# A change to a kernel

A Trainium2 kernel in raw Bass. Each change is traced through the code before it is run; then its result is given, and at the end why.

## The inputs

From the reference program:

~~~python
kernel_name = 'mk_adaln_ffn_d2_seqx_r4_22bd80'
~~~

The reference program's inputs, by name, type and shape:

~~~text
x: float32 [32, 64, 1024]
itok_B_0_15: int32 [32]
itok_B_3_7: int32 [32]
L0_cond_weights: float32 [16, 64, 64]
L0_ffn_lora_A: float32 [8, 16, 1024]
L0_ffn_lora_B: float32 [8, 1024, 16]
L0_ffn_W: float32 [1024, 1024]
L0_ffn_bias: float32 [1024]
L0_ffn_lora_weights: float32 [8]
L1_cond_A: float32 [8, 1024, 16]
L1_cond_B: float32 [8, 16, 1024]
L1_ffn_gate_codes: int32 [2752, 1024]
L1_ffn_gate_scales: float32 [2752, 16]
L1_ffn_up_codes: int32 [2752, 1024]
L1_ffn_up_scales: float32 [2752, 16]
L1_ffn_down_codes: int32 [1024, 2752]
L1_ffn_down_scales: float32 [1024, 43]
~~~

## The kernel

This version passes the check below. Parts that the changes do not touch are left out, as marked.

~~~python
from contextlib import ExitStack
import numpy as np
import concourse.bass as bass
from concourse import mybir
F32 = mybir.dt.float32
F32R = mybir.dt.float32r
I32 = mybir.dt.int32
ALU = mybir.AluOpType
ACT = mybir.ActivationFunctionType
ds = bass.ds
NF4 = [-1.0, -0.6961928009986877, -0.5250730514526367, -0.39491748809814453, -0.28444138169288635,
       -0.18477343022833234, -0.09105003625154495, 0.0, 0.07958029955625534, 0.16093020141124725,
       0.24611230194568634, 0.33791524171829224, 0.44070982933044434, 0.5626170039176941,
       0.7229568362236023, 1.0]
MID = 8
UPPER = [(0.08134990185499191, 0.07958029955625534), (0.0918029248714447, 0.06250645220279694),
         (0.12190713733434677, -0.046918708831071854), (0.2770431339740753, -0.9393019676208496)]
LOWER = [(0.09105003625154495, 0.09105003625154495), (0.09966794401407242, 0.11423040181398392),
         (0.1301555186510086, 0.2558600902557373), (0.30380719900131226, 1.430457592010498)]
LINES = [UPPER[0], UPPER[1], LOWER[0], LOWER[1], UPPER[2], LOWER[2], UPPER[3], LOWER[3]]
NLINES = len(LINES)
COMBOS = 7
def check_lines():
    for code, level in enumerate(NF4):
        at = [np.float32(np.float64(code - MID) * m + c) for m, c in UPPER + LOWER]
        up, low = max(0.0, *at[:4]), min(0.0, *at[4:])
        assert np.float32(up + low) == np.float32(level)
def adaln_ffn(nc, x, cond_id, adapter_id, cond_w, lora_a, lora_b, w0, bias0, lora_w, ad_a, ad_b,
              gate_codes, gate_scales, up_codes, up_scales, down_codes, down_scales, out):
    check_lines()
    SAMPLES, CH, D = x.shape
    P = 128
    ROWS = SAMPLES * CH
    NT = ROWS // P
    PER = P // CH
    DC = D // P
    HALF = 512
    NCOND = cond_w.shape[0]
    NAD, RANK, _ = ad_b.shape
    NR = NAD * RANK
    LORA_SCALE = 32 / lora_a.shape[1]
    HID = gate_codes.shape[0]
    BLK = D // gate_scales.shape[1]
    SB = gate_scales.shape[1]
    DSB = down_scales.shape[1]
    CHUNKS = HID // P
    REM = HID - CHUNKS * P
    G = 3
    GROUPS = CHUNKS // G
    NB = ROWS // HALF
    TPB = HALF // P
    ITER_A = 7
    UPI = 2 * CHUNKS // ITER_A
    TAIL_U = 2 * CHUNKS
    REST_U = TAIL_U + 1
    DOWN_U = REST_U + 1
    UNITS = DOWN_U + CHUNKS
    assert NR == P and 2 * REM == P and GROUPS * G == CHUNKS and ITER_A * UPI == TAIL_U
    assert UPI == 6 and NT == 2 * ITER_A + 2 and GROUPS % 2 == 1 and BLK == 64 and RANK == 16
    RING = 4
    x_rows = x.rearrange("s c d -> (s c) d")
    out_rows = out.rearrange("s c d -> (s c) d")
    x1_dram = nc.dram_tensor("x1_scratch", [ROWS, D], F32, kind="Internal").ap()
    ga_hi_dram = nc.dram_tensor("ga_hi_scratch", [CHUNKS + 1, P, 2 * P], F32, kind="Internal").ap()
    ga_lo_dram = nc.dram_tensor("ga_lo_scratch", [CHUNKS + 1, P, 2 * P], F32, kind="Internal").ap()
    with ExitStack() as ctx:
        def sb(name, shape, dt, where=ctx):
            return where.enter_context(nc.sbuf_tensor(name, shape, dt))
        def sem(name):
            return ctx.enter_context(nc.semaphore(name))
        ident = sb("ident", [P, P], F32)
        mid = sb("mid", [P, 1], I32)
        one = sb("one", [P, 1], F32)
        line_c = sb("line_c", [P, NLINES], F32)
        gu_scales = sb("gu_scales", [P, CHUNKS + 1, 2, SB], F32)
        d_scales = sb("d_scales", [P, DC, DSB], F32)
        mask = sb("mask", [P, SAMPLES], F32)
        bx_hi = sb("bx_hi", [P, ROWS], F32R)
        bx_lo = sb("bx_lo", [P, ROWS], F32R)
        codes = sb("codes", [P, 2, D], I32)
        ring = sb("ring", [P, RING, D], F32)
        lower = sb("lower", [P, D], F32)
        val = sb("val", [P, 2, D], F32)
        phase_a = ExitStack()
        we_hi = sb("we_hi", [P, DC, D], F32R, phase_a)
        we_lo = sb("we_lo", [P, DC, D], F32R, phase_a)
        xs = sb("xs", [P, 2, D], F32, phase_a)
        x1s = sb("x1s", [P, D], F32, phase_a)
        x1t = sb("x1t", [P, DC, P], F32, phase_a)
        y_hi = sb("y_hi", [P, DC, P], F32R, phase_a)
        y_lo = sb("y_lo", [P, DC, P], F32R, phase_a)
        cond_bd = sb("cond_bd", [P, NT, P], F32, phase_a)
        ad_bt = sb("ad_bt", [P, DC, P], F32, phase_a)
        ad_at = sb("ad_at", [P, DC, NAD, RANK], F32, phase_a)
# ... lines 95 to 109 left out
        part_f = sb("part_f", [P, 1], F32, phase_a)
        ad_araw = ring[:, 1, :].rearrange("p (n q r) -> p n q r", n=NAD, q=DC)
        lbq = ring[:, 0, :].rearrange("p (q n r) -> p q n r", n=NAD, q=DC)
        w_chunk = [x1s[:, :].rearrange("p (q j) -> p q j", q=DC), x1t[:, :, :]]
        phase_a.close()
        acc = sb("acc", [P, NT, D], F32)
        wd_hi = sb("wd_hi", [P, 2, G, D], F32R)
        wd_lo = sb("wd_lo", [P, 2, G, D], F32R)
        in_hi = sb("in_hi", [P, 2, G, HALF], F32R)
        in_lo = sb("in_lo", [P, 2, G, HALF], F32R)
        st_hi = sb("st_hi", [P, G, 2, P], F32R)
        st_lo = sb("st_lo", [P, G, 2, P], F32R)
        silu_g = sb("silu_g", [P, 2, HALF], F32)
        inter = sb("inter", [P, 2, HALF], F32)
        ps_y = ctx.enter_context(nc.psum_tensor("ps_y", [P, D], F32))
        ps_z = ctx.enter_context(nc.psum_tensor("ps_z", [P, D], F32))
        ps_t = ctx.enter_context(nc.psum_tensor("ps_t", [P, D], F32))
        ps_g = ctx.enter_context(nc.psum_tensor("ps_g", [P, HALF], F32))
        ps_u = ctx.enter_context(nc.psum_tensor("ps_u", [P, HALF], F32))
        ps_o = [ps_y, ps_z]
        ids_in = sem("ids_in")
        ad_ids_in = sem("ad_ids_in")
        lora_in = sem("lora_in")
        ad_b_in = sem("ad_b_in")
        ad_a_in = sem("ad_a_in")
# ... lines 135 to 150 left out
        mask_step = sem("mask_step")
        lw_ready = sem("lw_ready")
        ad_at_ready = sem("ad_at_ready")
        lb_scaled = sem("lb_scaled")
        setup_t = sem("setup_t")
        setup_evac = sem("setup_evac")
        we_mm = sem("we_mm")
        we_hi_ready = sem("we_hi_ready")
        we_lo_ready = sem("we_lo_ready")
        shifted = sem("shifted")
        lines = sem("lines")
        combo = sem("combo")
        scaled = sem("scaled")
        t_done = sem("t_done")
        wt_ready = sem("wt_ready")
        ga_mm = sem("ga_mm")
        ga_evac = sem("ga_evac")
        ga_step = sem("ga_step")
        ga_split = sem("ga_split")
        y_mm = sem("y_mm")
        y_hi_ready = sem("y_hi_ready")
        y_lo_ready = sem("y_lo_ready")
        z_mm = sem("z_mm")
        xb_ready = sem("xb_ready")
        x1_ready = sem("x1_ready")
# ... lines 176 to 184 left out
        silu_ready = sem("silu_ready")
        inter_ready = sem("inter_ready")
        in_hi_ready = sem("in_hi_ready")
        in_lo_ready = sem("in_lo_ready")
        down_mm = sem("down_mm")
        added = sem("added")
        REST = -1
        def loads_of(pair, par, behind_tail=False):
            return 16 * (pair + 1 + (behind_tail and par == 0))
        def chunk_no(g, b, k):
            return b if is_rest(g) else NB * (1 + G * g) + G * b + k
        def is_rest(g):
            return isinstance(g, int) and g == REST
        def next_chunk(g, b, k, last):
            if k < 0 or k >= G or (b == NB - 1 and last):
                return None
            if b == NB - 1:
                return (0 if is_rest(g) else g + 1), 0, k
            return (g, b + 1, k) if k == 0 or not is_rest(g) else None
        def chunk_slot(g, b, k):
            return b % 2 if is_rest(g) else (G * b + k) % 2
        def next_units(g):
            return DOWN_U if is_rest(g) else DOWN_U + G * (g + 1)
        def wait(eng, semaphore, count):
            if not isinstance(count, int) or count > 0:
                eng.wait_ge(semaphore, count)
        block = ctx.enter_context(nc.Block())
        @block.sync
        def _(sp):
            def load_x(tile, slot):
                if not isinstance(tile, int) or tile > 1:
                    sp.wait_ge(y_mm, tile - 1)
                    sp.wait_ge(xb_ready, tile - 1)
                sp.dma_start(xs[:, slot, :], x_rows[ds(tile * P, P), :]).then_inc(x_in[slot], 16)
            def load_gu(n, par, chunk):
                wait(sp, lines, NLINES * (n - 1))
                sp.dma_start(codes[:, par, :], (up_codes if par else gate_codes)[ds(chunk * P, P), :]
                             ).then_inc(codes_in[par], 16)
            def load_down(n, par, col, width):
                sp.wait_ge(lines, NLINES * (n - 1))
                sp.dma_start(codes[:, par, :].rearrange("p (t i) -> p t i", t=DC)[:, :, 0:width],
                             down_codes.rearrange("(t p) i -> p t i", p=P)[:, :, ds(col, width)]
                             ).then_inc(codes_in[par], 16)
            def store_x1(tile):
                sp.wait_ge(x1_ready, tile + 1)
                sp.dma_start(x1_dram[ds(tile * P, P), :], x1s[:, :]).then_inc(x1_out, 16)
            def store_ga(chunk):
                sp.wait_ge(ga_split, chunk + 1)
                for src, dst in ((ga_hi, ga_hi_dram), (ga_lo, ga_lo_dram)):
                    sp.dma_start(dst[ds(chunk, 1), :, :].rearrange("a p n -> p a n"),
                                 src[:, :].bitcast(F32).rearrange("p (a n) -> p a n", a=1)
                                 ).then_inc(ga_out, 16)
# ... lines 237 to 248 left out
            def iteration(i, first=False, last=False):
                for s in range(UPI):
                    n = UPI * i + s + 2
                    if not last or s < UPI - 2:
                        load_gu(n, s % 2, G * i + s // 2 + 1)
                    elif s == UPI - 2:
                        sp.wait_ge(lines, NLINES * (n - 1))
                        for half, src in enumerate((gate_codes, up_codes)):
                            sp.dma_start(codes[half * REM:(half + 1) * REM, 0, :], src[CHUNKS * P:HID, :]
                                         ).then_inc(codes_in[0], 16)
                    else:
                        load_down(n, 1, CHUNKS * P, REM)
                    if s == 1 and not first:
                        store_ga(G * i - 1)
                    if s % 3 == 2:
                        load_x(2 * i + 2 + s // 3, s // 3)
                        store_x1(2 * i + s // 3)
                    if s == 3:
                        store_ga(G * i)
                    if s == 5:
                        store_ga(G * i + 1)
# ... lines 270 to 281 left out
            for b in range(NB):
                sp.dma_start(acc[:, b * TPB:(b + 1) * TPB, :],
                             x1_dram[b * HALF:(b + 1) * HALF, :].rearrange("(t p) d -> p t d", p=P)
                             ).then_inc(acc_in[b], 16)
            with sp.Fori(1, CHUNKS // 2) as j:
# ... lines 287 to 294 left out
        def _(pool):
            pool.memset(ident[:, :], 0.0).then_inc(ident_ready, 1)
            pool.wait_ge(ident_ready, 1)
            pool.affine_select(out=ident[:, :], in_=ident[:, :], compare_op=ALU.not_equal, fill=1.0, base=0,
                               pattern=[[-1, P]], channel_multiplier=1).then_inc(ident_ready, 1)
            pool.iota(part_i[:, :], pattern=[[0, 1]], base=0, channel_multiplier=1).then_inc(part_ready, 1)
            def shift(pair, par, behind_tail=False):
                pool.wait_ge(codes_in[par], loads_of(pair, par, behind_tail))
                pool.tensor_tensor(codes[:, par, :], codes[:, par, :], mid[:, :].to_broadcast([P, D]), ALU.subtract
                                   ).then_inc(shifted, 1)
            def scale(n, par, scales, part=None):
                pool.wait_ge(combo, COMBOS * (n + 1))
                v = val[:, par, :].rearrange("p (b j) -> p b j", j=BLK) if part is None else part
                pool.tensor_tensor(v, v, scales, ALU.mult).then_inc(scaled, 1)
            def gu_scale(chunk, kind):
                return gu_scales[:, ds(chunk, 1), kind, :].rearrange("p a b -> p (a b)").unsqueeze(2
                                 ).to_broadcast([P, SB, BLK])
            def add_bias(tile, slot, i):
                pool.wait_ge(x_in[slot], 16 * (i + 1))
                wait(pool, x1_out, 16 * tile)
                wait(pool, x1t_mm, tile)
                pool.tensor_tensor(x1s[:, :], xs[:, slot, :], bias_b[:, :], ALU.add).then_inc(xb_ready, 1)
            def split_ga(chunk):
                pool.wait_ge(ga_evac, chunk + 1)
                wait(pool, ga_out, 32 * chunk)
                pool.tensor_tensor(ga_hi[:, :], ga_f[:, :], one[:, :].to_broadcast([P, 2 * P]), ALU.mult
                                   ).then_inc(ga_step, 1)
                pool.wait_ge(ga_step, chunk + 1)
                pool.tensor_tensor(ga_lo[:, :], ga_f[:, :], ga_hi[:, :].bitcast(F32), ALU.subtract
                                   ).then_inc(ga_split, 1)
            def split_bx(tile):
                hi, lo = bx_hi[:, ds(tile * P, P)], bx_lo[:, ds(tile * P, P)]
                pool.wait_ge(bx_masked, tile + 1)
                pool.tensor_tensor(hi, bx_f[:, :], one[:, :].to_broadcast([P, P]), ALU.mult
                                   ).then_inc(bx_step, 1)
                pool.wait_ge(bx_step, tile + 1)
                pool.tensor_tensor(lo, bx_f[:, :], hi.bitcast(F32), ALU.subtract).then_inc(bx_split, 1)
            def iteration(i, first=False, last=False):
                for s in range(UPI):
                    n, par = UPI * i + s, s % 2
                    shift(UPI // 2 * i + s // 2 + 1, par, last and s >= UPI - 2)
                    if s % 3 == 0:
                        add_bias(2 * i + s // 3, s // 3, i)
                    if s == 1 and not first:
                        split_bx(2 * i - 1)
                        split_ga(G * i - 1)
                    if s == 3:
                        split_ga(G * i)
                    if s == 4:
                        split_bx(2 * i)
                    if s == 5:
                        split_ga(G * i + 1)
                    scale(n, par, gu_scale(G * i + s // 2, par))
            pool.memset(mid[:, :], MID).then_inc(consts_ready, 1)
            pool.memset(one[:, :], 1.0).then_inc(consts_ready, 1)
            pool.wait_ge(consts_ready, 2)
            shift(0, 0)
            shift(0, 1)
            pool.wait_ge(bias_in, 16)
            pool.wait_ge(scales_in, 16 * 5)
            pool.wait_ge(we_mm, DC)
            iteration(0, first=True)
            with pool.Fori(1, ITER_A - 1) as i:
                iteration(i)
            iteration(ITER_A - 1, last=True)
            def scale_down(c, n, par):
                v = val[:, par, :].rearrange("p (t b j) -> p t b j", t=DC, j=BLK)
                scale(n, par, d_scales[:, :, ds(2 * c, 2)].unsqueeze(3).to_broadcast([P, DC, 2, BLK]), v)
# ... lines 363 to 373 left out
            split_bx(NT - 1)
            with pool.Fori(0, (CHUNKS - 3) // 2) as j:
                for par in range(2):
                    c = 2 * j + par
# ... lines 378 to 384 left out
        def _(act):
# ... lines 386 to 390 left out
            def load_w(jc):
                if jc >= 2:
                    act.wait_ge(we_mm, jc - 1)
                act.dma_start(w_chunk[jc % 2], w_qj[:, :, jc * P:(jc + 1) * P]).then_inc(w_in[jc % 2], 16)
# ... lines 395 to 399 left out
            act.dma_start(ad_ids[:, :], adapter_id.partition_broadcast(P)).then_inc(ad_ids_in, 16)
            act.dma_start(bias_b[:, :], bias0.partition_broadcast(P)).then_inc(bias_in, 16)
            for kind, src in enumerate((gate_scales, up_scales)):
                act.dma_start(gu_scales[:, 0:CHUNKS, kind, :],
                              src[0:CHUNKS * P, :].rearrange("(c p) b -> p c b", p=P)).then_inc(scales_in, 16)
                act.dma_start(gu_scales[kind * REM:(kind + 1) * REM, CHUNKS, 0, :], src[CHUNKS * P:HID, :]
                              ).then_inc(scales_in, 16)
            act.dma_start(d_scales[:, :, :], down_scales.rearrange("(t p) b -> p t b", p=P)
                          ).then_inc(scales_in, 16)
            def line(n, k, par):
                if k == 0:
                    act.wait_ge(shifted, n + 1)
                if k < RING:
                    wait(act, combo, COMBOS * n - 4 + k)
                elif k % 2 == 0:
                    act.wait_ge(combo, COMBOS * n + k // 2 - 1)
                slope, _ = LINES[k]
                act.activation(ring[:, k % RING, :], codes[:, par, :], ACT.Relu if k == 0 else ACT.Identity,
                               bias=line_c[:, k:k + 1], scale=slope).then_inc(lines, 1)
            def first_lines(n, par):
                for k in range(RING):
                    line(n, k, par)
            def last_lines(n, par):
                for k in range(RING, NLINES):
                    line(n, k, par)
            def evac_t(n, par):
                act.wait_ge(t_done, n + 1)
                wait(act, ga_mm, n - 1)
                act.activation(wt[:, par, :, :], ps_t[:, :].rearrange("p (q i) -> p q i", q=DC), ACT.Copy
                               ).then_inc(wt_ready, 1)
            def evac_y(tile):
                act.wait_ge(y_mm, tile + 1)
                wait(act, z_mm, tile)
                act.activation(y_hi[:, :, :].rearrange("p q t -> p (q t)"), ps_y[:, :], ACT.Copy
                               ).then_inc(y_hi_ready, 1)
            def evac_x1t(tile):
                act.wait_ge(x1t_mm, tile + 1)
                wait(act, bx_mm, tile)
                act.activation(x1t[:, :, :].rearrange("p q t -> p (q t)"), ps_y[:, :], ACT.Copy
                               ).then_inc(x1t_ready, 1)
            def evac_ga(chunk):
                act.wait_ge(ga_mm, 2 * chunk + 2)
                wait(act, ga_split, chunk)
                act.activation(ga_f[:, :], ps_g[:, 0:2 * P], ACT.Copy).then_inc(ga_evac, 1)
            act.wait_ge(setup_t, 1)
            act.activation(lbt[:, :], ps_t[:, :], ACT.Copy).then_inc(setup_evac, 1)
            act.wait_ge(setup_t, 2)
            act.activation(ad_bt[:, :, :].rearrange("p q t -> p (q t)"), ps_y[:, :], ACT.Copy
                           ).then_inc(setup_evac, 1)
            act.wait_ge(line_c_ready, NLINES)
            act.wait_ge(ad_at_ready, 1)
            for jc in range(DC):
                if jc < RING:
                    line(0, jc, 0)
                if jc + 2 < DC:
                    load_w(jc + 2)
# ... lines 456 to 460 left out
            def iteration(i, first=False):
                for s in range(UPI):
                    n, par, tile = UPI * i + s, s % 2, 2 * i + s // 3
                    if s % 3 == 0:
                        evac_y(tile)
                    line(n + 1, 0, 1 - par)
                    line(n + 1, 1, 1 - par)
                    if s % 3 == 2:
                        evac_x1t(tile)
                    line(n + 1, 2, 1 - par)
                    line(n + 1, 3, 1 - par)
                    if s == 1 and not first:
                        evac_ga(G * i - 1)
                    if s in (3, 5):
                        evac_ga(G * i + s // 2 - 1)
                    if s > 0 or not first:
                        evac_t(n - 1, 1 - par)
                    last_lines(n + 1, 1 - par)
# ... lines 479 to 482 left out
            first_lines(REST_U, 1)
            evac_t(TAIL_U - 1, 1)
            last_lines(REST_U, 1)
            evac_ga(CHUNKS - 1)
            evac_t(TAIL_U, 0)
            evac_x1t(NT - 2)
            act.wait_ge(ga_mm, TAIL_U + 1)
            act.wait_ge(ga_split, CHUNKS)
            act.activation(ga_f[:, 0:P], ps_g[:, 0:P], ACT.Copy)
            act.activation(ga_f[:, P:P + REM], ps_g[:, REM:P], ACT.Copy)
            act.activation(ga_f[:, P + REM:2 * P], ps_g[:, 0:REM], ACT.Copy).then_inc(ga_evac, 1)
            evac_y(NT - 1)
            evac_x1t(NT - 1)
            def stage(g, k):
                chunk = CHUNKS if is_rest(g) else G * g + k
                for dst, src in ((st_hi, ga_hi_dram), (st_lo, ga_lo_dram)):
                    act.dma_start(dst[:, k:k + 1, :, :].bitcast(F32).rearrange("p a m i -> p a (m i)"),
                                  src[ds(chunk, 1), :, :].rearrange("a p n -> p a n")).then_inc(stage_in[k], 16)
            def silu(g, b, k):
                q, rows = chunk_no(g, b, k), REM if is_rest(g) else P
                act.wait_ge(gu_mm, q + 1)
                wait(act, inter_ready, q - 1)
                act.activation(silu_g[0:rows, chunk_slot(g, b, k), :], ps_g[0:rows, :], ACT.Silu
                               ).then_inc(silu_ready, 1)
            def inter_hi(g, b, k):
                q, rows = chunk_no(g, b, k), REM if is_rest(g) else P
                act.wait_ge(inter_ready, q + 1)
                act.activation(in_hi[0:rows, b % 2, k, :], inter[0:rows, chunk_slot(g, b, k), :], ACT.Copy
                               ).then_inc(in_hi_ready, 1)
            def evac_wd(n, gpar, k):
                act.wait_ge(t_done, n + 1)
                act.activation(wd_hi[:, gpar, k, :], ps_t[:, :], ACT.Copy).then_inc(wd_hi_ready, 1)
            def group(g, gpar, last=False):
                n0, npar = next_units(g), 1 - gpar
                for b in range(NB):
                    for s in range(TPB):
                        if b == 0 and s == 0 and not last:
                            first_lines(n0, npar)
                        work = next_chunk(g, b, s - 1, last)
                        if work:
                            silu(*work)
                            if b == NB - 2 and not last:
                                stage(0 if is_rest(g) else g + 1, s - 1)
                        if b < G and s < 2 and not last:
                            line(n0 + b, RING + 2 * s, (npar + b) % 2)
                            line(n0 + b, RING + 2 * s + 1, (npar + b) % 2)
                        if work:
                            inter_hi(*work)
                    if b > 0 and not last:
                        evac_wd(n0 + b - 1, npar, b - 1)
                    if b < G - 1 and not last:
                        first_lines(n0 + b + 1, (npar + b + 1) % 2)
            act.wait_ge(ga_out, 32 * (CHUNKS + 1))
            act.wait_ge(bx_split, NT)
            act.wait_ge(x1_out, 16 * NT)
            stage(REST, 0)
            for k in range(1, G):
                stage(0, k)
# ... lines 541 to 549 left out
        def _(dve):
            for k, (_, at_mid) in enumerate(LINES):
                dve.memset(line_c[:, k:k + 1], at_mid).then_inc(line_c_ready, 1)
            dve.memset(cond_bd[:, :, :], 0.0).then_inc(bd_zeroed, 1)
            dve.wait_ge(lora_in, 16 * 3)
            dve.tensor_scalar(lw[:, :], lw[:, :], LORA_SCALE, None, ALU.mult).then_inc(lw_ready, 1)
            dve.wait_ge(lw_ready, 1)
            lb_n = lb[:, :, :, :].rearrange("p n q r -> p n (q r)")
            dve.tensor_tensor(lb_n, lb_n, lw[:, :].unsqueeze(2).to_broadcast([P, NAD, P]), ALU.mult
                              ).then_inc(lw_ready, 1)
            dve.wait_ge(lw_ready, 2)
# ... lines 561 to 567 left out
            dve.tensor_copy(part_f[:, :], part_ad[:, :]).then_inc(mask_step, 1)
            dve.wait_ge(mask_step, 2)
            dve.wait_ge(ad_ids_in, 16)
            dve.tensor_scalar(mask[:, :], ad_ids[:, :], part_f[:, 0:1], None, ALU.is_equal
                              ).then_inc(mask_step, 1)
            for jc in range(DC):
                dve.wait_ge(we_hi_ready, jc + 1)
                dve.tensor_tensor(we_lo[:, jc, :].rearrange("j (p q) -> j q p", q=DC),
                                  ps_o[1 - jc % 2][:, :].rearrange("j (q p) -> j q p", q=DC),
                                  we_hi[:, jc, :].bitcast(F32).rearrange("j (p q) -> j q p", q=DC),
                                  ALU.subtract).then_inc(we_lo_ready, 1)
            def combine(n, par, ops):
                up, low = val[:, par, :], lower[:, :]
                for op in ops:
                    if op == 0:
                        dve.wait_ge(lines, NLINES * n + 2)
                        wait(dve, t_done, n - 1)
                        ins = dve.tensor_tensor(up, ring[:, 0, :], ring[:, 1, :], ALU.max)
                    elif op == 1:
                        dve.wait_ge(lines, NLINES * n + 4)
                        wait(dve, combo, COMBOS * n)
                        ins = dve.scalar_tensor_tensor(out=low, in0=ring[:, 2, :], scalar=0.0, in1=ring[:, 3, :],
                                                       op0=ALU.min, op1=ALU.min)
                    elif op < COMBOS - 1:
                        dve.wait_ge(lines, NLINES * n + op + 3)
                        dve.wait_ge(combo, COMBOS * n + op - 1)
                        ins = (dve.tensor_tensor(up, up, ring[:, op - 2, :], ALU.max) if op % 2 == 0 else
                               dve.tensor_tensor(low, low, ring[:, op - 2, :], ALU.min))
                    else:
                        dve.wait_ge(combo, COMBOS * n + COMBOS - 1)
                        ins = dve.tensor_tensor(up, up, low, ALU.add)
                    ins.then_inc(combo, 1)
            def low_y(tile):
                dve.wait_ge(y_hi_ready, tile + 1)
                dve.tensor_tensor(y_lo[:, :, :].rearrange("p q t -> p (q t)"), ps_y[:, :],
                                  y_hi[:, :, :].bitcast(F32).rearrange("p q t -> p (q t)"), ALU.subtract
                                  ).then_inc(y_lo_ready, 1)
            def sum_x1(tile):
                dve.wait_ge(z_mm, tile + 1)
                dve.wait_ge(xb_ready, tile + 1)
                dve.tensor_tensor(x1s[:, :], ps_z[:, :], x1s[:, :], ALU.add).then_inc(x1_ready, 1)
            def mask_bx(tile):
                dve.wait_ge(bx_mm, tile + 1)
                wait(dve, bx_split, tile)
                dve.tensor_tensor(bx_f[:, :].rearrange("p (s c) -> p s c", c=CH),
                                  ps_u[:, 0:P].rearrange("p (s c) -> p s c", c=CH),
                                  mask[:, ds(PER * tile, PER)].unsqueeze(2).to_broadcast([P, PER, CH]), ALU.mult
                                  ).then_inc(bx_masked, 1)
            def iteration(i, first=False):
                for s in range(UPI):
                    n, par, tile = UPI * i + s, s % 2, 2 * i + s // 3
                    combine(n, par, (0, 1))
                    if s % 3 == 0:
                        low_y(tile)
                    combine(n, par, (2, 3, 4))
                    if s == 3 or (s == 0 and not first):
                        mask_bx(tile - 1)
                    combine(n, par, (5, 6))
                    if s % 3 == 1:
                        sum_x1(tile)
            dve.wait_ge(mask_step, 3)
            iteration(0, first=True)
            with dve.Fori(1, ITER_A) as i:
                iteration(i)
            combine(TAIL_U, 0, (0, 1))
            low_y(NT - 2)
            combine(TAIL_U, 0, (2, 3, 4))
            mask_bx(NT - 3)
            combine(TAIL_U, 0, (5, 6))
            combine(REST_U, 1, range(COMBOS))
            sum_x1(NT - 2)
            low_y(NT - 1)
            mask_bx(NT - 2)
            sum_x1(NT - 1)
            mask_bx(NT - 1)
            def product(g, b, k):
                q, rows, slot = chunk_no(g, b, k), REM if is_rest(g) else P, chunk_slot(g, b, k)
                dve.wait_ge(silu_ready, q + 1)
                dve.tensor_tensor(inter[0:rows, slot, :], ps_u[0:rows, :], silu_g[0:rows, slot, :], ALU.mult
                                  ).then_inc(inter_ready, 1)
            def product_low(g, b, k):
                q, rows, slot = chunk_no(g, b, k), REM if is_rest(g) else P, chunk_slot(g, b, k)
                dve.wait_ge(in_hi_ready, q + 1)
                dve.tensor_tensor(in_lo[0:rows, b % 2, k, :], inter[0:rows, slot, :],
                                  in_hi[0:rows, b % 2, k, :].bitcast(F32), ALU.subtract).then_inc(in_lo_ready, 1)
            def low_wd(n, gpar, k):
                dve.wait_ge(wd_hi_ready, n - REST_U + 1)
                dve.tensor_tensor(wd_lo[:, gpar, k, :], ps_t[:, :], wd_hi[:, gpar, k, :].bitcast(F32), ALU.subtract
                                  ).then_inc(wd_lo_ready, 1)
            def accumulate(g, t):
                r = t if is_rest(g) else NT * (g + 1) + t
                if is_rest(g) and t % TPB == 0:
                    dve.wait_ge(acc_in[t // TPB], 16)
                dve.wait_ge(down_mm, r + 1)
                dve.tensor_tensor(acc[:, t, :], ps_o[t % 2][:, :], acc[:, t, :], ALU.add).then_inc(added, 1)
            def group(g, gpar, last=False):
                n0, npar = next_units(g), 1 - gpar
                for b in range(NB):
                    for s, ops in enumerate(((0, 1, 2), (3, 4), (5,), (6,))):
# ... lines 667 to 669 left out
                        if b < G and not last:
                            combine(n0 + b, (npar + b) % 2, ops)
                        if work:
                            product_low(*work)
                        if s == TPB - 1 and b > 0 and not last:
                            low_wd(n0 + b - 1, npar, b - 1)
                        accumulate(g, TPB * b + s)
            low_wd(REST_U, 1, 0)
# ... lines 678 to 685 left out
        def _(pe):
            pe.wait_ge(ident_ready, 2)
            pe.wait_ge(lb_scaled, 1)
            for q in range(DC):
                ins = pe.transpose(ps_t[:, q * P:(q + 1) * P], lbq[:, q, :, :].rearrange("p n r -> p (n r)"), ident[:, :])
            ins.then_inc(setup_t, 1)
            pe.wait_ge(ad_b_in, 16)
            for q in range(DC):
                ins = pe.transpose(ps_y[:, q * P:(q + 1) * P], ad_braw[:, q * P:(q + 1) * P], ident[:, :])
            ins.then_inc(setup_t, 1)
            pe.wait_ge(setup_evac, 1)
            for jc in range(DC):
# ... lines 698 to 706 left out
                for q in range(DC):
                    ins = pe.matmul(ps[:, q * P:(q + 1) * P], w_chunk[jc % 2][:, q, :], ident[:, :],
                                    start=False, stop=q % 4 == 3)
                ins.then_inc(we_mm, 1)
            def cond_y(tile, slot, loads):
                pe.wait_ge(x_in[slot], 16 * loads)
                wait(pe, x1t_ready, tile)
                for jc in range(DC):
                    ins = pe.matmul(ps_y[:, jc * P:(jc + 1) * P], xs[:, slot, jc * P:(jc + 1) * P],
                                    cond_bd[:, ds(tile, 1), :].rearrange("p a n -> p (a n)"),
                                    start=True, stop=True)
                ins.then_inc(y_mm, 1)
            def ffn_z(tile, part):
                if part == 0:
                    pe.wait_ge(y_lo_ready, tile + 1)
                    wait(pe, x1_ready, tile)
                for jc in range(part * DC // 2, (part + 1) * DC // 2):
                    for p, (y, w) in enumerate(((y_hi, we_hi), (y_hi, we_lo), (y_lo, we_hi))):
                        for h in range(2):
                            ins = pe.matmul(ps_z[:, h * HALF:(h + 1) * HALF], y[:, jc, :],
                                            w[:, jc, h * HALF:(h + 1) * HALF],
                                            start=jc == 0 and p == 0, stop=jc == DC - 1 and p == 2)
                if part == 1:
                    ins.then_inc(z_mm, 1)
            def turn_x1(tile):
                pe.wait_ge(x1_ready, tile + 1)
                for q in range(DC):
                    ins = pe.transpose(ps_y[:, q * P:(q + 1) * P], x1s[:, q * P:(q + 1) * P], ident[:, :])
                ins.then_inc(x1t_mm, 1)
            def adapter_bx(tile):
                pe.wait_ge(x1t_ready, tile + 1)
                wait(pe, bx_masked, tile)
                for q in range(DC):
                    ins = pe.matmul(ps_u[:, 0:P], ad_bt[:, q, :], x1t[:, q, :], start=q == 0, stop=q == DC - 1)
                ins.then_inc(bx_mm, 1)
            def turn_unit(n, par):
                pe.wait_ge(scaled, n + 1)
                wait(pe, wt_ready, n)
                v = val[:, par, :].rearrange("i (p q) -> i q p", q=DC)
                for q in range(DC):
                    ins = pe.transpose(ps_t[:, q * P:(q + 1) * P], v[:, q, :], ident[:, :])
                ins.then_inc(t_done, 1)
            def adapter_ga(n, par, chunk):
                pe.wait_ge(wt_ready, n + 1)
                if par == 0:
                    wait(pe, ga_evac, chunk)
                for q in range(DC):
                    ins = pe.matmul(ps_g[:, par * P:(par + 1) * P], ad_at[:, q, :, :].rearrange("p n r -> p (n r)"), wt[:, par, q, :],
                                    start=q == 0, stop=q == DC - 1)
                ins.then_inc(ga_mm, 1)
            def iteration(i, first=False):
                for half in range(2):
                    tile = 2 * i + half
                    for s in range(3):
                        n, par = UPI * i + 3 * half + s - 1, (half + s + 1) % 2
                        chunk = G * i + (3 * half + s - 1) // 2
                        unit = not (first and half == 0 and s == 0)
                        if s == 2:
                            turn_x1(tile)
                        if unit:
                            turn_unit(n, par)
                        if s < 2:
                            ffn_z(tile, s)
                        else:
                            cond_y(tile + 1, 1 - half, i + 1 + half)
                        if unit:
                            adapter_ga(n, par, chunk)
                    adapter_bx(tile)
# ... lines 775 to 794 left out
            def turn_down(n, par):
                pe.wait_ge(scaled, n + 1)
                wait(pe, wd_lo_ready, n - REST_U)
                for t in range(DC):
                    ins = pe.transpose(ps_t[:, t * P:(t + 1) * P], val[:, par, t * P:(t + 1) * P], ident[:, :])
                ins.then_inc(t_done, 1)
            def gate_up(g, b, k):
                q = chunk_no(g, b, k)
                if b == 0:
                    loads = 1 if is_rest(g) else g + 1 + (k == 0)
                    pe.wait_ge(stage_in[k], 32 * loads)
                wait(pe, silu_ready, q)
                wait(pe, inter_ready, q)
                cols = slice(b * HALF, (b + 1) * HALF)
                for m, ps in enumerate((ps_g, ps_u)):
                    for p, (w, v) in enumerate(((st_hi, bx_hi), (st_hi, bx_lo), (st_lo, bx_hi))):
                        ins = pe.matmul(ps[:, :], w[:, k, m, :], v[:, cols], start=p == 0, stop=p == 2)
                ins.then_inc(gu_mm, 1)
            def down(g, b, s, gpar):
                chunks, rows = (1, REM) if is_rest(g) else (G, P)
                t = TPB * b + s
                if s == 0:
                    pe.wait_ge(in_lo_ready, chunk_no(g, b, chunks - 1) + 1)
                if s == 0 and b == 0:
                    pe.wait_ge(wd_lo_ready, 1 if is_rest(g) else 1 + G * (g + 1))
                wait(pe, added, (t if is_rest(g) else NT * (g + 1) + t) - 1)
                for k in range(chunks):
                    for p, (v, w) in enumerate(((in_hi, wd_hi), (in_hi, wd_lo), (in_lo, wd_hi))):
                        for h in range(2):
                            ins = pe.matmul(ps_o[t % 2][:, h * HALF:(h + 1) * HALF],
                                            v[0:rows, b % 2, k, s * P:(s + 1) * P],
                                            w[0:rows, gpar, k, h * HALF:(h + 1) * HALF],
                                            start=k == 0 and p == 0, stop=k == chunks - 1 and p == 2)
                ins.then_inc(down_mm, 1)
            def group(g, gpar, last=False):
                n0, npar = next_units(g), 1 - gpar
                for b in range(NB):
                    for s in range(TPB):
                        down(g, b, s, gpar)
                        work = next_chunk(g, b, s, last)
                        if work:
                            gate_up(*work)
                        if s == 1 and b > 0 and not last:
                            turn_down(n0 + b - 1, (npar + b - 1) % 2)
# ... lines 839 to 848 left out
_INS = ["x", "itok_B_0_15", "itok_B_3_7", "L0_cond_weights", "L0_ffn_lora_A", "L0_ffn_lora_B", "L0_ffn_W",
        "L0_ffn_bias", "L0_ffn_lora_weights", "L1_cond_A", "L1_cond_B", "L1_ffn_gate_codes",
        "L1_ffn_gate_scales", "L1_ffn_up_codes", "L1_ffn_up_scales", "L1_ffn_down_codes", "L1_ffn_down_scales"]
def kernel(**inputs):
# ... lines 853 to 858 left out
    for name in _INS:
        a = _np.ascontiguousarray(inputs[name])
        arrays[f"in_{name}"] = a
        args.append(nc.dram_tensor(f"in_{name}", a.shape, _mybir.dt.from_np(a.dtype), kind="ExternalInput").ap())
    shape = inputs["x"].shape
    out = nc.dram_tensor("out", shape, _mybir.dt.float32, kind="ExternalOutput").ap()
# ... lines 865 to 868 left out
~~~

## The check

Each version is built for the chip and then run in the instruction-level simulator with its race detector on. The run must end, and the outputs must be finite and agree with the reference within bounds. A version can fail by a data race, a semaphore race, a deadlock, NaN or inf, wrong values, a read of memory that it has not written, or a refusal by the build. The simulator fills memory that was never written with NaN and refuses most reads of bytes that still belong to an earlier tile.

## Change 1, to the kernel above

~~~diff
--- before.py
+++ after.py
@@ -17,12 +17,14 @@
          (0.12190713733434677, -0.046918708831071854), (0.2770431339740753, -0.9393019676208496)]
 LOWER = [(0.09105003625154495, 0.09105003625154495), (0.09966794401407242, 0.11423040181398392),
          (0.1301555186510086, 0.2558600902557373), (0.30380719900131226, 1.430457592010498)]
-LINES = [UPPER[0], UPPER[1], LOWER[0], LOWER[1], UPPER[2], LOWER[2], UPPER[3], LOWER[3]]
+LINES = [UPPER[1], LOWER[0], LOWER[1], UPPER[2], LOWER[2], UPPER[3], LOWER[3]]
 NLINES = len(LINES)
+TAKEN_BY = [1, 2, 2, 3, 4, 5, 6]
 COMBOS = 7
 def check_lines():
     for code, level in enumerate(NF4):
         at = [np.float32(np.float64(code - MID) * m + c) for m, c in UPPER + LOWER]
+        at[0] = np.float32(np.float32(code - MID) * np.float32(UPPER[0][0])) + np.float32(UPPER[0][1])
         up, low = max(0.0, *at[:4]), min(0.0, *at[4:])
         assert np.float32(up + low) == np.float32(level)
 def adaln_ffn(nc, x, cond_id, adapter_id, cond_w, lora_a, lora_b, w0, bias0, lora_w, ad_a, ad_b,
@@ -79,7 +81,7 @@
         bx_lo = sb("bx_lo", [P, ROWS], F32R)
         codes = sb("codes", [P, 2, D], I32)
         ring = sb("ring", [P, RING, D], F32)
-        lower = sb("lower", [P, D], F32)
+        lower = sb("lower", [P, 2, D], F32)
         val = sb("val", [P, 2, D], F32)
         phase_a = ExitStack()
         we_hi = sb("we_hi", [P, DC, D], F32R, phase_a)
@@ -119,7 +121,6 @@
         in_lo = sb("in_lo", [P, 2, G, HALF], F32R)
         st_hi = sb("st_hi", [P, G, 2, P], F32R)
         st_lo = sb("st_lo", [P, G, 2, P], F32R)
-        silu_g = sb("silu_g", [P, 2, HALF], F32)
         inter = sb("inter", [P, 2, HALF], F32)
         ps_y = ctx.enter_context(nc.psum_tensor("ps_y", [P, D], F32))
         ps_z = ctx.enter_context(nc.psum_tensor("ps_z", [P, D], F32))
@@ -160,6 +161,7 @@
         shifted = sem("shifted")
         lines = sem("lines")
         combo = sem("combo")
+        summed = sem("summed")
         scaled = sem("scaled")
         t_done = sem("t_done")
         wt_ready = sem("wt_ready")
@@ -304,6 +306,8 @@
                                    ).then_inc(shifted, 1)
             def scale(n, par, scales, part=None):
                 pool.wait_ge(combo, COMBOS * (n + 1))
+                pool.tensor_tensor(val[:, par, :], val[:, par, :], lower[:, par, :], ALU.add).then_inc(summed, 1)
+                pool.wait_ge(summed, n + 1)
                 v = val[:, par, :].rearrange("p (b j) -> p b j", j=BLK) if part is None else part
                 pool.tensor_tensor(v, v, scales, ALU.mult).then_inc(scaled, 1)
             def gu_scale(chunk, kind):
@@ -409,12 +413,13 @@
             def line(n, k, par):
                 if k == 0:
                     act.wait_ge(shifted, n + 1)
-                if k < RING:
-                    wait(act, combo, COMBOS * n - 4 + k)
-                elif k % 2 == 0:
-                    act.wait_ge(combo, COMBOS * n + k // 2 - 1)
+                if k >= RING:
+                    act.wait_ge(combo, COMBOS * n + TAKEN_BY[k - RING] + 1)
+                else:
+                    before = max(j for j in range(NLINES) if j % RING == k)
+                    wait(act, combo, COMBOS * (n - 1) + TAKEN_BY[before] + 1)
                 slope, _ = LINES[k]
-                act.activation(ring[:, k % RING, :], codes[:, par, :], ACT.Relu if k == 0 else ACT.Identity,
+                act.activation(ring[:, k % RING, :], codes[:, par, :], ACT.Identity,
                                bias=line_c[:, k:k + 1], scale=slope).then_inc(lines, 1)
             def first_lines(n, par):
                 for k in range(RING):
@@ -501,8 +506,8 @@
             def silu(g, b, k):
                 q, rows = chunk_no(g, b, k), REM if is_rest(g) else P
                 act.wait_ge(gu_mm, q + 1)
-                wait(act, inter_ready, q - 1)
-                act.activation(silu_g[0:rows, chunk_slot(g, b, k), :], ps_g[0:rows, :], ACT.Silu
+                wait(act, in_lo_ready, q - 1)
+                act.activation(inter[0:rows, chunk_slot(g, b, k), :], ps_g[0:rows, :], ACT.Silu
                                ).then_inc(silu_ready, 1)
             def inter_hi(g, b, k):
                 q, rows = chunk_no(g, b, k), REM if is_rest(g) else P
@@ -524,8 +529,8 @@
                             if b == NB - 2 and not last:
                                 stage(0 if is_rest(g) else g + 1, s - 1)
                         if b < G and s < 2 and not last:
-                            line(n0 + b, RING + 2 * s, (npar + b) % 2)
-                            line(n0 + b, RING + 2 * s + 1, (npar + b) % 2)
+                            for k in range(RING + 2 * s, min(RING + 2 * s + 2, NLINES)):
+                                line(n0 + b, k, (npar + b) % 2)
                         if work:
                             inter_hi(*work)
                     if b > 0 and not last:
@@ -577,25 +582,31 @@
                                   we_hi[:, jc, :].bitcast(F32).rearrange("j (p q) -> j q p", q=DC),
                                   ALU.subtract).then_inc(we_lo_ready, 1)
             def combine(n, par, ops):
-                up, low = val[:, par, :], lower[:, :]
+                up, low = val[:, par, :], lower[:, par, :]
                 for op in ops:
                     if op == 0:
-                        dve.wait_ge(lines, NLINES * n + 2)
+                        dve.wait_ge(shifted, n + 1)
                         wait(dve, t_done, n - 1)
-                        ins = dve.tensor_tensor(up, ring[:, 0, :], ring[:, 1, :], ALU.max)
-                    elif op == 1:
-                        dve.wait_ge(lines, NLINES * n + 4)
-                        wait(dve, combo, COMBOS * n)
-                        ins = dve.scalar_tensor_tensor(out=low, in0=ring[:, 2, :], scalar=0.0, in1=ring[:, 3, :],
-                                                       op0=ALU.min, op1=ALU.min)
-                    elif op < COMBOS - 1:
-                        dve.wait_ge(lines, NLINES * n + op + 3)
-                        dve.wait_ge(combo, COMBOS * n + op - 1)
-                        ins = (dve.tensor_tensor(up, up, ring[:, op - 2, :], ALU.max) if op % 2 == 0 else
-                               dve.tensor_tensor(low, low, ring[:, op - 2, :], ALU.min))
+                        slope, at_mid = UPPER[0]
+                        ins = dve.tensor_scalar(up, codes[:, par, :], slope, at_mid, ALU.mult, ALU.add)
                     else:
-                        dve.wait_ge(combo, COMBOS * n + COMBOS - 1)
-                        ins = dve.tensor_tensor(up, up, low, ALU.add)
+                        k = TAKEN_BY.index(op)
+                        dve.wait_ge(lines, NLINES * n + k + (2 if op == 2 else 1))
+                        if op == 2:
+                            wait(dve, summed, n - 1)
+                        else:
+                            dve.wait_ge(combo, COMBOS * n + (1 if op == 1 else op - 1))
+                        line = ring[:, k % RING, :]
+                        if op == 1:
+                            ins = dve.scalar_tensor_tensor(out=up, in0=up, scalar=0.0, in1=line,
+                                                           op0=ALU.max, op1=ALU.max)
+                        elif op == 2:
+                            ins = dve.scalar_tensor_tensor(out=low, in0=line, scalar=0.0, in1=ring[:, k + 1, :],
+                                                           op0=ALU.min, op1=ALU.min)
+                        elif op % 2 == 1:
+                            ins = dve.tensor_tensor(up, up, line, ALU.max)
+                        else:
+                            ins = dve.tensor_tensor(low, low, line, ALU.min)
                     ins.then_inc(combo, 1)
             def low_y(tile):
                 dve.wait_ge(y_hi_ready, tile + 1)
@@ -643,7 +654,7 @@
             def product(g, b, k):
                 q, rows, slot = chunk_no(g, b, k), REM if is_rest(g) else P, chunk_slot(g, b, k)
                 dve.wait_ge(silu_ready, q + 1)
-                dve.tensor_tensor(inter[0:rows, slot, :], ps_u[0:rows, :], silu_g[0:rows, slot, :], ALU.mult
+                dve.tensor_tensor(inter[0:rows, slot, :], ps_u[0:rows, :], inter[0:rows, slot, :], ALU.mult
                                   ).then_inc(inter_ready, 1)
             def product_low(g, b, k):
                 q, rows, slot = chunk_no(g, b, k), REM if is_rest(g) else P, chunk_slot(g, b, k)
~~~

### Trace

1. The diff in order.
   - `LINES` drops `UPPER[0]` (8 to 7 entries). `TAKEN_BY = [1, 2, 2, 3, 4, 5, 6]` is new, and `check_lines` recomputes `at[0]` with two fp32 roundings.
   - `lower` becomes `[P, 2, D]`; `silu_g` is removed; semaphore `summed` is added.
   - Pool `scale` adds `lower[:, par, :]` into `val[:, par, :]`, increments `summed`, waits, then multiplies.
   - ACT `line` gets new waits on `combo`, and Relu is gone. `silu` writes `inter` and waits on `in_lo_ready`. The line loop in ACT `group` is clipped to `NLINES`.
   - DVE `combine` op 0 becomes a `tensor_scalar` on `codes`; the other ops are renumbered. `product` works in place in `inter`.

2. Arithmetic. Op 0 gives (code-8)*slope + c, and op 1 does max(max(up, 0), line 0), which replaces the lost Relu. `UPPER[0]` decides only codes 8 and 9. The slope 0.08134990185499191 is NF4[9]-NF4[8], a multiple of 2^-27 in [0.0625, 0.125), so it is an exact fp32 value. Code 8 gives c, and code 9 sums exactly to NF4[9]. At code 7 the line is about -0.0018, clamped by 0; at code 10 it is 0.2423, below line `UPPER[1]`. The assert holds. An int32 input is converted to fp32 by VectorE (the Trainium skill, VectorE page), exactly for such small integers.

3. Which line does each op take? With k = `TAKEN_BY.index(op)`: op 1 takes k=0 (U1, slot 0); op 2 takes k=1 and 2 (L0, L1, slots 1, 2); op 3 takes k=3 (U2, slot 3); op 4 takes k=4 (L2, slot 0); op 5 takes k=5 (U3, slot 1); op 6 takes k=6 (L3, slot 2). Odd ops act on `up`, even ones on `low`. Waits on `lines`: op 1 at 7n+1, op 2 at 7n+3, op 3 at 7n+4, then 7n+5, 7n+6, 7n+7. Each covers its line.

4. Are ring slots overwritten early? Line 4 (slot 0) waits for 7n+2, so op 1 is done; lines 5 and 6 wait for 7n+3, so op 2 is done. For the next unit `before` is 4, 5, 6, 3, giving waits of 7(n-1)+5, +6, +7, +4: exactly ops 4, 5, 6, 3. For n=0 all are at most 0 and skipped by `wait`.

5. Read-after-write inside DVE. Op 1 waits for 7n+1, op 3 for 7n+2, op 4 for 7n+3 (op 2 wrote `low`), op 5 for 7n+4, op 6 for 7n+5. Op 2 has no `combo` wait, but it reads only ring slots and writes `low`. Its earlier user is unit n-2, closed by `wait(dve, summed, n - 1)`: Pool's add of n-2 is complete, and that add waited for 7(n-1). Units 0 and 1 have different parities and no earlier user.

6. Does the new read of `codes` race with the reload? The load for unit n waits for `lines` of 7(n-1), so all lines of n-2 are finished. Line 4 of n-2 started only after `combo` reached 7(n-2)+2, hence after its op 0. The load therefore follows op 0, and Pool's in-place shift follows the load through `codes_in`. On the front side, op 0 waits `shifted` n+1. Closed by line 4's wait.

7. `val`. Op 0 of n writes `val[par]`; `wait(dve, t_done, n - 1)` says PE has turned n-2, which followed `scaled`, which followed Pool's add and multiply. Pool waits for `combo` 7(n+1), so both accumulators are final, and for `summed` n+1 before the in-place multiply. That is the wait between these two dependent Pool instructions. `summed` rises once per `scale`, as `scaled` does; lines 363 to 373 hold some calls unseen, but PE's `scaled` counts need one per unit as well.

8. Can the tighter waits deadlock in phase A? Line 2 of n+1 now needs op 6 of n. Before op 6, DVE may run `low_y`, whose `evac_y` heads the same ACT step, and `mask_bx(tile - 1)`. For tile=2i+1, unit 6i+3: `adapter_bx(2i)` needs `adapter_ga(6i+1)`, which needs `evac_t(6i+1)`, issued in ACT step 6i+2, before line 2 of 6i+4. For unit 6i+6: `adapter_ga(6i+4)` needs `evac_t(6i+4)` and `evac_ga(3i+1)`, both in step 6i+5 or before. `sum_x1` stands after op 6. The wait on `summed` n-1 is already implied by op 0's `t_done` n-1. In the tail, line 2 of unit 43 waits for op 6 of 42, behind `mask_bx(13)`, whose producers sit in the last iteration. No cycle follows; lines 479 to 482 are unseen, but the diff leaves them alone.

9. Phase B order. ACT step s=0 issues lines 4 and 5, s=1 issues line 6 only (`min(8, 7)`). DVE does ops 0 to 2 at s=0, 3 and 4 at s=1, 5 at s=2, 6 at s=3. Line 5 needs op 2, which depends on lines 0 to 2. At block end `first_lines` needs op 6 of s=3; that op stands before `product_low` and `low_wd`, and the ACT work for both (`inter_hi`, `evac_wd`) precedes `first_lines`. It closes.

10. Shared `inter`. `silu(q)` writes the slot that q-2 used: 12 chunks per group and 4 in the rest group keep the parity alternating. `in_lo_ready` at q-1 means `product_low(q-2)` finished, and that one followed `inter_hi(q-2)` through `in_hi_ready`, so both readers are done. Could this wait block? `gate_up(q)` waits `inter_ready` q, meaning `product(q-1)`, which stands after `product_low(q-2)` on DVE; `silu` waits for that matmul anyway. For q=0 and 1 the wait is skipped. `product` reads `inter` after `silu_ready` q+1 and writes the same pattern back; one operand is in PSUM, which is legal. `inter_hi` waits `inter_ready` as before.

11. Space. With D=1024, CHUNKS=21, DC=8, SB=16, DSB=43, NT=16, the base outside `mask` is 512+8+28+2816+1376+16384+8192+16384+8192+8192 = 62084 bytes. Phase B adds 65536+49152+24576+6144+4096 = 149504: 211588, against 211592 before, so it does not grow (4096 moved from `silu_g` to `lower`, `line_c` lost 4). Phase A printed buffers add 106500, in all 168584, under about 212,800 by about 44,200; lines 95 to 109 are unseen, and the names used later (`wt` 8192, `ga_*` 3072, `bx_f` 512, four of about 4096) come to about 28 KB. It fits as far as shown. `inter` now lies where `silu_g` lay relative to the phase base, with the same first writer, so reuse of phase A bytes is ordered as before.

12. Names and operands. `silu_g` has no printed use left. The `line` local in `combine` is inside DVE's function, so ACT's `line` is untouched. Pool's add has three fp32 SBUF operands. One extra semaphore fits the 256 on the core, of which some are reserved. `line_c_ready` rises 7 times and is awaited at `NLINES` = 7. A hidden alias of `lower` in the omitted setup lines cannot be excluded, and nothing printed shows one.

13. Weighing. No fault was met. The riskiest new access is DVE's read of `codes` in op 0 against the reload two units later; line 4's wait for 7n+2 before `lines` can reach 7(n+1) closes it. The forecast is that the check passes, the remaining doubt lying in the unseen setup lines.

Verdict before the run: it passes the check (chance of passing: 88 in 100).

### Result

The version deadlocked.

~~~text
DeadlockException: Deadlock detected!
simulate(): machine quiescent with 56 timeline(s) still parked — deadlock:
  core 0 I-119: parked on SemWait { wait: SyncWait { sync_type: semaphore, id: 139, ant_name: Some("lines"), wait_mode: sem_ge_imm, wait_value: Some(7), wait_reg: None }, receive_overhead_ns: 0 }
  core 0 I-1966: parked on SemWait { wait: SyncWait { sync_type: semaphore, id: 150, ant_name: Some("y_hi_ready"), wait_mode: sem_ge_imm, wait_value: Some(1), wait_reg: None }, receive_overhead_ns: 7 }
  core 0 I-3342: parked on SemWait { wait: SyncWait { sync_type: semaphore, id: 151, ant_name: Some("y_lo_ready"), wait_mode: sem_ge_imm, wait_value: Some(1), wait_reg: None }, receive_overhead_ns: 29 }
[cut]
~~~

## Trying a fix

The cut message shows one waiter parked on `lines` at 7, which fits SP's `load_gu` for n=2, and another on `y_hi_ready` at 1, which is `low_y(0)` on DVE. DVE has issued ops 0 and 1 of unit 0, so `combo` can reach only 2. The change makes line 5 wait for `TAKEN_BY[1] + 1` = 3, hence op 2, which stands behind `low_y(0)`. ACT likely issues `last_lines(0, 0)` in left-out lines 456 to 460, before `evac_y(0)`, so neither engine moves. Before the change, the last lines needed at most count 2. The same cycle recurs at every s % 3 == 0, since ACT's previous step ends in `last_lines`, and at `TAIL_U` with `low_y(NT - 2)`. Op 2 must precede `low_y` at both places; ring slots 1 and 2 still need their wait, so lowering it would race.

~~~diff
--- before.py
+++ after.py
@@ -628,8 +628,8 @@
                 for s in range(UPI):
                     n, par, tile = UPI * i + s, s % 2, 2 * i + s // 3
-                    combine(n, par, (0, 1))
+                    combine(n, par, (0, 1, 2))
                     if s % 3 == 0:
                         low_y(tile)
-                    combine(n, par, (2, 3, 4))
+                    combine(n, par, (3, 4))
                     if s == 3 or (s == 0 and not first):
                         mask_bx(tile - 1)
@@ -641,7 +641,7 @@
             with dve.Fori(1, ITER_A) as i:
                 iteration(i)
-            combine(TAIL_U, 0, (0, 1))
+            combine(TAIL_U, 0, (0, 1, 2))
             low_y(NT - 2)
-            combine(TAIL_U, 0, (2, 3, 4))
+            combine(TAIL_U, 0, (3, 4))
             mask_bx(NT - 3)
             combine(TAIL_U, 0, (5, 6))
~~~

Op 2 needs only lines 0 to 2 and `summed` n-1, already implied by op 0's `t_done` wait, so `combo` reaches 7n+3 before `low_y` and ACT can go on to `evac_y`. Each unit still makes seven increments in order, and space is unchanged. The new need of line 1 for op 5, behind `mask_bx`, has its producers in earlier ACT steps. A fault in the left-out tail or in phase B, hidden so far, remains the main risk. Chance of passing: 87 in 100.

The patched version passed the check.

The run confirms that all units now finish under the race detector; the patched version was not run on a chip. The patch cures the fault and keeps the whole change. `low_y` now stands behind op 2, one `combine` op later. That "Op 2 must precede `low_y`" is too strong: an `evac_y` ahead of the last lines could also break the cycle. The places of `last_lines(0, 0)` and `evac_y(NT - 2)` were guessed; no run tested the `TAIL_U` hunk alone.

## Why change 1 failed

The deciding rule is that an engine takes its waits in program order: a count can be reached only if nothing in front of the instruction that supplies it waits for something the waiting engine issues later. The Trainium skill's page on hangs lists unsatisfiable semaphore waits as a cause of hangs, so a chip would hang too (not run).

Before the change, lines 4 to 7 needed at most `combo` 7n+2. Ops 0 and 1, both in front of `low_y`, supplied it.

The trace in hindsight. Step 8 went wrong. It tested only line 2 of unit n+1 against op 6, and cleared `low_y` with "whose `evac_y` heads the same ACT step". The assumption was that ACT reaches that step freely. But `last_lines(n + 1, 1 - par)` ends each ACT step, and line 5's new dependence on op 2 was never set beside `low_y`.

Step 9 did name that dependence ("Line 5 needs op 2"), but only for phase B.

The printed code alone shows the cycle at unit 3. ACT step 2 issues line 5 of unit 3, waiting for `combo` 7*3+3 = 24. DVE issues op 2 of unit 3 after `low_y(1)`, which needs `y_hi_ready` 2, and `evac_y(1)` stands in ACT step 3.

Step 13 therefore ranked the `codes` reload as the riskiest access, when the changed wait counts were.

To carry over. When a change raises the count an engine waits for, find the instruction that supplies the new count. Then list every wait in front of it on its own engine, and check that none of them is fed, directly or through other engines, by something the waiting engine issues later.
